# A change to a kernel

A Trainium2 kernel in raw Bass for eight cores. Each change is traced through the code before it is run; then its result is given, and at the end why.

## The inputs

From the reference program:

~~~python
kernel_name = 'mk_conv_preact_d2_conv_nchw256_r2_b7f186'
~~~

The reference program's inputs, by name, type and shape, before any split over the cores:

~~~text
x: float32 [16, 128, 56, 56]
L0_conv_ke_w: float32 [128, 16, 3, 3]
L0_conv_ke_g: float32 [128]
L0_conv_ke_b: float32 [128]
L0_conv_em1_w: float32 [64, 128, 1, 1]
L0_conv_em1_g: float32 [64]
L0_conv_em1_b: float32 [64]
L0_conv_em2_w: float32 [144, 32, 1, 1]
L0_conv_em2_bias: float32 [144]
L0_conv_gn_g: float32 [144]
L0_conv_gn_b: float32 [144]
L0_conv_c1_w: float32 [128, 64, 1, 1]
L0_conv_c1_g: float32 [128]
L0_conv_c1_b: float32 [128]
L0_conv_bn_g: float32 [128]
L0_conv_bn_b: float32 [128]
L0_conv_se1_w: float32 [64, 128, 1, 1]
L0_conv_se1_bias: float32 [64]
L0_conv_se_g: float32 [64]
L0_conv_se_b: float32 [64]
L0_conv_se2_w: float32 [256, 64, 1, 1]
L0_conv_se2_bias: float32 [256]
L1_conv_offset_w: float32 [18, 128, 3, 3]
L1_conv_offset_b: float32 [18]
L1_conv_deform_w: float32 [128, 128, 3, 3]
L1_conv_gn_gamma: float32 [128]
L1_conv_gn_beta: float32 [128]
~~~

## The kernel

This version passes the check below. Parts that the changes do not touch are left out, as marked.

~~~python
from contextlib import ExitStack
import numpy as np
import concourse.bass as bass
from concourse import mybir
from concourse.alu_op_type import AluOpType as ALU
ACT = mybir.ActivationFunctionType
F32 = mybir.dt.float32
F32R = mybir.dt.float32r
BF16 = mybir.dt.bfloat16
I32 = mybir.dt.int32
C = 128
CORES = 8
IMAGES = 2
HW = 56
PIX = HW * HW
PADW = HW + 2
TAPS = 9
ROWS = 8
CHUNKS = HW // ROWS
CPX = ROWS * HW
EPS = 1e-5
BN_SCALE = float(np.float32(1.0) / np.sqrt(np.float32(1.0 + EPS)))
HID = 64
SP = 8
KGROUPS = C // SP
REACH = 2
WIN = 11
TSTEP = WIN - 2 * (REACH + 1)
TILES = (HW - WIN) // TSTEP + 1
EDGE = WIN - REACH - 1
# ... lines 31 to 38 stand in the diff
CROWS = 5
OFFK = 3 * REP + CROWS
HAT_TAPS = 5
HAT_GROUPS = -(-TAPS // HAT_TAPS)
HAT_ONE = HAT_TAPS * WIN
HAT_LOW = 64
HAT_ROWS = HAT_LOW + HAT_ONE
OFF_ROUNDS = ((0, 1, 2, 3), (4, 5, 6))
QUARTER = 32
# ... lines 48 to 54 left out
SLOW_SRC = SLOW_ROWS * HW
# ... lines 56 to 80 left out
    at = tuple(range(n)) if last else SAMPLES_AT
    return [at.index(t)] if t in at else []
SAMPLES_AT = (0, 1, 3, 4, 6, 7)
BANDS = IMAGES * TILES
# ... lines 85 to 90 left out
HATS_AT = (2, 5)
# ... lines 92 to 95 left out
def new_chunks(order):
    need, seen = [], set()
    for s in range(TILES):
        rows = range(START[order[s]], START[order[s]] + SIZE[order[s]])
# ... lines 100 to 103 left out
NEW_CHUNKS = [new_chunks(order) for order in ORDERS]
def ring_uses():
# ... lines 106 to 111 left out
    for s in range(1, BANDS + 1):
        per = 1 if s < BANDS else 2
        for t in range(TAPS):
# ... lines 115 to 117 left out
            if s == BANDS and t in LAST_AT:
                k = LAST_AT.index(t)
                share(s, t, s - 1, 0, range(k * LAST_TAPS, (k + 1) * LAST_TAPS))
        uses[s][TAPS] += [("sample", s - 1, k) for k in pieces_at(band_of(s - 1), TAPS, s == BANDS)]
    share(BANDS, TAPS, BANDS - 1, 1, range(TAPS))
    return uses, work
def hats_at(g, t):
# ... lines 125 to 134 stand in the diff
TAP_ORDER = (0, 5, 6, 7, 8, 1, 2, 3, 4)
PAIR_FIRST, PAIR_SECOND = (1, 3), (2, 4)
PAIR_ADDED = (3, 5)
ADDS = TAPS - 1 - len(PAIR_FIRST)
# ... lines 139 to 153 left out
def work_order():
# ... lines 155 to 171 left out
    for s in range(CHUNKS + 2):
        conv, mixed = s < CHUNKS, 1 <= s <= CHUNKS
# ... lines 174 to 258 left out
ORDER_PLACE = {stage: i for i, stage in enumerate(ORDER_OF_WORK)}
SMALLS = ("x_mean", "w_mean", "rows", "hidden", "logits", "x1_mean", "d_mean", "far")
SMALL = {stage: i for i, stage in enumerate(stage for stage in ORDER_OF_WORK if stage[0] in SMALLS)}
ROOTS = ("x_scale", "w_scale", "x1_scale", "d_scale")
ROOT = {stage: i for i, stage in enumerate(stage for stage in ORDER_OF_WORK if stage[0] in ROOTS)}
# ... lines 264 to 270 stand in the diff
            if latest.get(b) is not None and latest[b] not in before:
                before.append(latest[b])
            latest[b] = use
            taken[b] = len(places)
        places[use] = banks, before
# ... lines 276 to 285 left out
    for stage, *at in ORDER_OF_WORK:
# ... lines 287 to 296 left out
        elif stage == "tap":
            n, c, p = at
            u = c * TAPS + p
            if n == 0:
                take(("tap", n, u), (1, 2, 5)[u % 3])
            else:
                take(("tap", n, u), u % 4 if step is None else side(step))
        elif stage == "off" and at[2] == 0:
            take(("off", *at[:2]), 4 + at[1] if at[0] == 0 else 7)
# ... lines 306 to 313 stand in the diff
            for i, p, taps in CONV_WORK[step][t]:
                if taps[0] == 0:
                    held.add(ring(("conv", i, p)))
                if taps[-1] == TAPS - 1:
                    b = places["conv", i, p][0][0]
# ... lines 319 to 323 left out
BANKS = bank_uses()
class Steps:
    def __init__(self, sem, per):
        self.sem, self.per = sem, per
    def value(self, image, k):
        return image * self.per + k
def build(nc, dram):
    x_d, out_d = dram["x"], dram["out"]
    ctx = ExitStack()
    with ctx:
        def sb(name, shape, dt=F32, scope=ctx):
            return scope.enter_context(nc.sbuf_tensor(name, shape, dt))
        def sem(name, per=0):
            s = ctx.enter_context(nc.semaphore(name))
            return Steps(s, per)
# ... lines 339 to 348 left out
        last_tap = slice(0, KGROUPS)
        inv_hi = sb("inv_hi", [C, TAPS, C], F32R)
        inv_lo = sb("inv_lo", [C, TAPS, C], F32R)
        off_w = sb("off_w", [C, TAPS, REP])
        def_w = sb("def_w", [C, TAPS, C])
        se1_w = sb("se1_w_sb", [C, HID])
# ... lines 355 to 362 stand in the diff
        idle = sb("idle", [C, 4])
        x_0 = sb("x_0", [C, PIX])
        x_1 = sb("x_1", [C, PIX])
        k_im = sb("k_im", [C, PIX])
# ... lines 367 to 391 left out
        far = sb("far", [C, IMAGES * rounds + 2])
# ... lines 393 to 396 left out
        with ExitStack() as early:
            stage = [sb(f"stage_{i}", [STAGED, QUARTERS, n * PADW], scope=early) for i, n in enumerate(staged_rows)]
            vp_0 = sb("vp_0", [C, PADW, PADW], scope=early)
            h_0 = sb("h_0", [C, PIX], F32R, scope=early)
# ... lines 401 to 407 stand in the diff
        xp_of = xp_0, xp
        vp_of = vp_0, vp
        h_of = h_0, h_im
        k_of = d_im, k_im
# ... lines 412 to 415 left out
        R_of = R_0, y_im[:, :].bitcast(BF16)[0:OFFK, 0:PIX]
# ... lines 417 to 432 left out
        pair = [ctx.enter_context(nc.psum_tensor(f"pair{i}", [C, 2, 512], F32)) for i in range(4)]
        bank = [pair[i // 2][:, i % 2, :] for i in range(8)]
# ... lines 435 to 492 left out
        off_mid = sem("off_mid", rounds)
        off_ready = sem("off_ready", rounds)
        off_moved = [sem(f"off_moved_{c}", 16 * 3) for c in range(CHUNKS)]
# ... lines 496 to 507 stand in the diff
        win_read = sem("win_read")
        slot_mm = sem("slot_mm")
        slot_read = sem("slot_read")
# ... lines 511 to 539 left out
        PROD_SLOTS = CHUNKS - len(PAIR_ADDED)
# ... lines 541 to 549 left out
        def s_of(g):
            return field_of(g)[0:SRC]
        def s_tap(q):
            return s_of(q // TAPS)[:, q % TAPS].rearrange("p r w -> p (r w)")
        def group(k):
            return range(WIN_TILES * k, min(WIN_TILES * (k + 1), TILES))
        def across(tiles):
            return slice(START[tiles[0]], START[tiles[-1]] + SIZE[tiles[-1]])
        def part_of(i, p):
            tiles = PARTS[i][p]
# ... lines 560 to 566 stand in the diff
                 (gn3[:], "gn3"), (gsel[:], "gsel"), (ident[:], "ident"), (ones[:], "ones"),
                 (se1_w[:], "se1_w"), (se2_w[:], "se2_w"), (off_w[:], "off_w"), (def_w[:], "def_w"),
                 (far_w[:], "far_w"), (slow_bias[:], "slow_bias")]
        EARLY_LOADS = 11
# ... lines 571 to 577 left out
        def of(n, i):
            first = n % IMAGES * 4 + i
# ... lines 580 to 590 left out
        def offsets_split(engine, ops, n, i, parts, rests):
            rows = len(OFF_ROUNDS[i]) * REP
# ... lines 593 to 596 left out
            ops.tensor_tensor(third, rest, second, ALU.subtract).then_inc(off_ready.sem, 1)
        block = ctx.enter_context(nc.Block())
        @block.sync
        def _(sp):
            def load_x(n):
                for i, (lo, hi) in enumerate(((0, HALF * CPX), (HALF * CPX, PIX))):
                    sp.dma_start(x_of[n][:, lo:hi], x_d[n][:, lo:hi]).then_inc(x_in[n][i].sem, 16)
            def stage_image(n):
                for g, (cs, b) in enumerate(zip(KE_GROUPS[n], KE_BUFFER[n])):
                    if g < 2:
                        sp.wait_ge(xp_ready.sem, xp_ready.value(n, g + 1))
                    if g >= 2:
                        sp.wait_ge(ke_mm.sem, ke_mm.value(n, KE_GROUPS[n][g - 2][-1] + 1))
                    elif n > 0:
                        before = max(i for i, used in enumerate(KE_BUFFER[n - 1]) if used == b)
                        sp.wait_ge(ke_mm.sem, ke_mm.value(n - 1, KE_GROUPS[n - 1][before][-1] + 1))
                    size = (len(cs) * ROWS + 2) * PADW - 2
                    for i in range(QUARTERS):
                        rows = xp_of[n][i * QUARTER:(i + 1) * QUARTER].rearrange("p h w -> p (h w)")
# ... lines 616 to 619 left out
            def load_coords(n):
                sp.wait_ge(r_cleared.sem, n + 1)
                sp.dma_start(R_of[n][3 * REP:OFFK, :], dram["coords"]).then_inc(coords_in.sem, 16)
            def move_offsets(n, parts, R):
                for i, cs in enumerate(OFF_ROUNDS):
                    sp.wait_ge(off_ready.sem, off_ready.value(n, i + 1))
                    for j, c in enumerate(cs):
# ... lines 627 to 632 stand in the diff
                    sp.wait_ge(y2_ready.sem, y2_ready.value(n, end))
                    sp.dma_start(out_d[index][:, at * CPX:end * CPX], d[:, at * CPX:end * CPX]).then_inc(out_stored.sem, 16)
                    at = end
            sp.dma_start(pair_avg[:], dram["pair_avg"]).then_inc(pair_in.sem, 16)
            load_x(0)
# ... lines 638 to 644 stand in the diff
                sp.dma_start(tile, dram[name]).then_inc(late_in.sem, 16)
# ... lines 646 to 651 stand in the diff
            sp.wait_ge(out_stored.sem, stored)
            sp.wait_ge(flag_set.sem, 1)
            with sp.If(sp.value_load(flag_i[0:1, 0:1], min_val=0, max_val=C) > 0):
                sp.dma_start(slow_sel, dram["slow_sel"]).then_inc(slow_in.sem, 16)
                for m in range(IMAGES):
                    move_offsets(IMAGES + m, parts_of[0], R_of[0])
                    store_out(IMAGES + m, d_im, m, (FINISH,))
                sp.wait_ge(out_stored.sem, stored + 16 * IMAGES)
        @block.gpsimd
        def _(pool):
            pool.memset(half_neg[:], -0.5).then_inc(pool_set.sem, 1)
            for im in PADDED:
                for edge in (0, PADW - 1):
                    pool.memset(im[:, edge, :], 0.0).then_inc(pool_set.sem, 1)
# ... lines 666 to 672 stand in the diff
                pool.tensor_tensor(rstd[:, of(n, kind)], var[:, of(n, kind)], half_neg[:], ALU.pow
                                   ).then_inc(gn_rstd.sem, 1)
            def take_wait(i):
# ... lines 676 to 685 left out
            def windows(g, k):
# ... lines 687 to 694 left out
                for j in range(len(group(k))):
                    last = pool.tensor_copy(
                        win[:, w % 2, j * SRC:(j + 1) * SRC].rearrange("p (r w) -> p r w", w=WIN),
                        xp1_of[d][:, y:y + WIN, x + TSTEP * j:x + TSTEP * j + WIN])
                last.then_inc(win_copied.sem, 1)
            def clear_offsets(n):
                pool.wait_ge(x1_moments_ready.sem, n + 1)
                pool.memset(R_of[n][0:3 * REP, :], 0.0).then_inc(r_cleared.sem, 1)
# ... lines 703 to 731 left out
            with pool.If(pool.value_load(flag_i[0:1, 0:1], min_val=0, max_val=C) > 0):
                for m in range(IMAGES):
                    root(m, slow_root(m), GN_X1)
                    pool.wait_ge(xp1_ready.sem, xp1_ready.value(IMAGES + m + 1, 0))
                    for k in range(SLOW_GROUPS):
# ... lines 737 to 740 left out
                        pool.tensor_copy(rows3(win[:, k % 2, 0:WIN_TILES * SLOW_SRC]),
                                         xp1[:, y:y + SLOW_ROWS * WIN_TILES, 1:1 + HW]).then_inc(slow_copied.sem, 1)
# ... lines 743 to 748 left out
        def _(act):
# ... lines 750 to 763 left out
            def k_relu(n, c):
# ... lines 765 to 770 left out
                nc.scalar.activation(chunk(k_of[n], c), bank[BANKS["ke", n, c][0][0]][:, 0:CPX], ACT.Relu, scale=bns[:, 0:1],
                                     bias=vec("ke_b"), accum_out=sums[:, 0, n, c:c + 1]).then_inc(k_ready.sem, 1)
            def v_scale(n, c):
                act.wait_ge(c1_mm.sem, c1_mm.value(n, c + 1))
                nc.scalar.activation(shifted(vp_of[n], 4, c), rows3(bank[BANKS["c1", n, c][0][0]][:, 0:CPX]), ACT.Identity,
                                     scale=bns[:, 1:2], bias=vec("c1_b")).then_inc(v_ready.sem, 1)
            def h_relu(n, c):
# ... lines 778 to 783 left out
                nc.scalar.activation(h_full[:, u % 2, :], z[HID:C], ACT.Relu, scale=bns[HID:C, 2:3],
                                     bias=vec("em1_b")[HID:C]).then_inc(h_read.sem, 1)
            def y_relu(n, c):
                act.wait_ge(added.sem, added.value(n, (c + 1) * ADDS))
                nc.scalar.activation(chunk(y_of[n], c), chunk(y_of[n], c), ACT.Relu, scale=bns[:, 3:4],
                                     bias=vec("bn_b"), accum_out=sums[:, 1, n, c:c + 1]).then_inc(y_ready.sem, 1)
            def y_scale(n, i):
                if i == 0:
                    act.wait_ge(att_chain.sem, att_chain.value(n + 1, 0))
                nc.scalar.activation(chunk(y_of[n], i), chunk(y_of[n], i), ACT.Copy, scale=att[:, 0:1]).then_inc(y_scaled.sem, 1)
            def offsets_first(n, i, place, parts):
                rows = len(OFF_ROUNDS[i]) * REP
                act.wait_ge(off_mm.sem, off_mm.value(n, i + 1))
                nc.scalar.activation(parts[0:rows, 0, i, :], place[0:rows, 0:CPX], ACT.Identity,
                                     bias=vec("offset_b", rows)).then_inc(off_hi.sem, 1)
            def read_sample(i, k):
# ... lines 800 to 802 left out
                act.wait_ge(slot_mm.sem, SLOT["sample", i, k] + 1)
                src = bank[BANKS["sample", i, k][0][0]][:, 0:nt * n]
                to = field_of(i)[:, t0:t0 + nt, :, across(tiles)]
                if len(tiles) == 1:
                    to = to.rearrange("p t r w -> p (t r) w")
                    src = src.rearrange("p (q w) -> p q w", w=SIZE[tiles[0]])
                else:
                    to = to.rearrange("p t r (j w) -> p j (t r) w", j=len(tiles))
                    src = src.rearrange("p (j q w) -> p j q w", j=len(tiles), w=SIZE[tiles[0]])
                nc.scalar.activation(to, src, ACT.Copy, scale=-1.0).then_inc(slot_read.sem, 1)
            def read_conv(i, p):
                b = band_of(i)
                cols, n = part_of(i, p)
                act.wait_ge(slot_mm.sem, SLOT["conv", i, p] + 1)
# ... lines 817 to 842 stand in the diff
                act.wait_ge(logit_ready.sem, n + 1)
                nc.scalar.activation(att[:, 4:6], att[:, 2:4], ACT.Exp).then_inc(exp_ready.sem, 1)
            def finish(n, i, d):
                act.wait_ge(d_scale.sem, n + 1)
                nc.scalar.activation(chunk(d, i), chunk(d, i), ACT.Relu, scale=shift[:, of(n, 2)], bias=shift[:, of(n, 3)]
# ... lines 848 to 872 left out
            with act.If(act.value_load(flag_i[0:1, 0:1], min_val=0, max_val=C) > 0):
                act.wait_ge(late_in.sem, N_LATE)
                for m in range(IMAGES):
# ... lines 876 to 878 left out
                    for c in range(CHUNKS):
                        for t in range(TAPS):
# ... lines 881 to 885 left out
                            nc.scalar.activation(slow_x[0:SLOW_SRC], slow_x[0:SLOW_SRC], ACT.Relu, scale=-1.0,
                                                 bias=1.0).then_inc(slow_hx.sem, 1)
                            for u in range(SLOW_CHUNKS):
                                if u >= 2:
                                    act.wait_ge(slow_s.sem, r * SLOW_CHUNKS + u - 1)
                                nc.scalar.activation(slow_y[0:SLOW_SRC, u % 2, :], bank[1][0:SLOW_SRC, 0:CPX], ACT.Abs,
                                                     bias=slow_bias[:, u:u + 1]).then_inc(slow_ay.sem, 1)
# ... lines 893 to 896 left out
                        nc.scalar.activation(chunk(d_im, c), bank[5][:, 0:CPX], ACT.Copy).then_inc(slow_dv.sem, 1)
# ... lines 898 to 901 left out
        def _(dve):
            def prepare():
                nc.vector.memset(far[:], 0.0).then_inc(vecs_set.sem, 1)
# ... lines 905 to 909 left out
                nc.vector.tensor_tensor(em2_lo[:], em2_w[:], em2_hi[:], ALU.subtract).then_inc(vecs_set.sem, 1)
# ... lines 911 to 983 left out
            def weights(n, part):
# ... lines 985 to 996 left out
                nc.vector.tensor_tensor(inv_lo[:, taps, :], w_full, inv_hi[:, taps, :], ALU.subtract).then_inc(w_ready.sem, 1)
            def tap(n, c, p):
# ... lines 999 to 1004 left out
                elif p in PAIR_SECOND:
                    if c:
                        dve.wait_ge(pair_ready.sem, pair_ready.value(n, (c - 1) * len(PAIR_ADDED) + PAIR_SECOND.index(p) + 1))
# ... lines 1008 to 1016 left out
                if p in PAIR_ADDED:
# ... lines 1018 to 1020 left out
                    nc.vector.tensor_tensor(first, first, prod(n, PROD_SLOTS + j), ALU.add).then_inc(pair_ready.sem, 1)
# ... lines 1022 to 1052 left out
            def x1_sum(n, i):
# ... lines 1054 to 1059 left out
                if i >= 2:
                    c = i - 2
                    dve.wait_ge(x1_ready.sem, x1_ready.value(n, c + 1))
                    last = nc.vector.bn_stats(st[:, c, :], chunk(x, c))
# ... lines 1064 to 1078 left out
            def offsets_rest(n, i, place, parts, rests):
                rows = len(OFF_ROUNDS[i]) * REP
                dve.wait_ge(off_hi.sem, off_hi.value(n, i + 1))
                nc.vector.scalar_tensor_tensor(rests[0:rows, i, :], place[0:rows, 0:CPX], vec("offset_b", rows), parts[0:rows, 0, i, :],
                                               ALU.add, ALU.subtract).then_inc(off_rest.sem, 1)
            def offsets_reach(n, i, parts):
                rows = len(OFF_ROUNDS[i]) * REP
# ... lines 1086 to 1088 left out
            def far_most():
                n = IMAGES * rounds
                dve.wait_ge(far_part.sem, n)
                chain(far_chain, 0)(nc.vector.tensor_reduce(far[:, n:n + 1], far[:, 0:n], AX, ALU.max))
                nc.vector.tensor_scalar(far[:, n + 1:n + 2], far[:, n:n + 1], float(REACH), None, ALU.is_ge
                                        ).then_inc(far_ready.sem, 1)
            def far_flag():
                i = SMALL["far",]
                dve.wait_ge(small_mm.sem, i + 1)
# ... lines 1098 to 1113 stand in the diff
                tiles = group(k)
                place = bank[BANKS["sources", w][0][0]]
                dve.wait_ge(win_mm.sem, w + 1)
                if g:
                    dve.wait_ge(slot_mm.sem, SLOT["sample", g - 1, last_piece(band_of(g - 1), tiles[-1])] + 1)
                nc.vector.tensor_copy(gT[:, tiles[0]:tiles[-1] + 1, :], place[0:SRC, 0:len(tiles) * C].rearrange(
                    "p (j c) -> p j c", c=C)).then_inc(win_read.sem, 1)
            def band_stats(g):
                d, s = divmod(g, TILES)
                b = band_of(g)
                dve.wait_ge(slot_read.sem, SLOT["conv", g, len(PARTS[g]) - 1] + 1)
# ... lines 1125 to 1139 stand in the diff
                    band_stats(g - 3)
                if g == BANDS and t == TAPS:
                    band_stats(g - 2)
                    band_stats(g - 1)
            def d_moments(n):
                dve.wait_ge(d_stats.sem, (n + 1) * TILES)
                moments(chain(d_chain, n), std[:], MV_D, d_moments_ready)
            def d_norm(n, i, j):
# ... lines 1148 to 1153 left out
                nc.vector.tensor_tensor(shift[:, of(n, 3)], vec("gn_beta"), tmp, ALU.subtract).then_inc(d_scale.sem, 1)
# ... lines 1155 to 1184 left out
            with dve.If(dve.value_load(flag_i[0:1, 0:1], min_val=0, max_val=C) > 0):
                for m in range(IMAGES):
                    dve.wait_ge(out_stored.sem, 16 * (sum(len(ends) for ends in OUT_PARTS) + m))
                    for c in range(CHUNKS):
                        got = nc.vector.bn_stats(st[:, c, :], chunk(x_of[m], c))
# ... lines 1190 to 1199 left out
                    for c in range(CHUNKS):
# ... lines 1201 to 1214 left out
                        nc.vector.bn_stats(std[:, c, :], bank[5][:, 0:CPX]).then_inc(slow_stats.sem, 1)
# ... lines 1216 to 1219 left out
        def _(pe):
            mm = nc.tensor.matmul
            def bank_free(*use):
                for kind, *at in BANKS[use][1]:
                    if kind in SMALLS:
                        pe.wait_ge(small_read.sem, SMALL[(kind, *at)] + 1)
# ... lines 1226 to 1231 left out
                    elif kind == "em2":
                        pe.wait_ge(em2_read.sem, em2_read.value(at[0], at[1] + 1))
                    elif kind == "tap":
                        pe.wait_ge(prod_ready.sem, prod_ready.value(at[0], at[1] + 1))
                    elif kind == "off":
                        pe.wait_ge(off_rest.sem, off_rest.value(at[0], at[1] + 1))
# ... lines 1238 to 1244 stand in the diff
                        pe.wait_ge(slot_read.sem, SLOT[(kind, *at)] + 1)
            def keep_clock(times, chunks=0):
                if chunks:
# ... lines 1248 to 1250 left out
            def group_mean(kind, ready, image):
                pe.wait_ge(ready.sem, image + 1)
                mm(small[:, 0:3], pair_avg[:], mv[:, kind, :], start=True, stop=True).then_inc(small_mm.sem, 1)
            def kernel_mean(n):
                pe.wait_ge(w_moments_ready.sem, n + 1)
                mm(small[:, 0:3], gsel[:], mvw[:], start=True, stop=False)
                mm(small[:, 0:3], gsel[last_tap], mvw2, start=False, stop=True).then_inc(small_mm.sem, 1)
            def kernel_rows(n, part):
                pe.wait_ge(diag_ready.sem, diag_ready.value(n, part + 1))
                mm(small[:, 0:3 * C], ones[:], diag[:, 3 * part:3 * part + 3, :].rearrange("p t c -> p (t c)"), start=True, stop=True
                   ).then_inc(small_mm.sem, 1)
            def ke(n, c, row):
# ... lines 1263 to 1269 left out
                for i in range(QUARTERS):
                    seen = stage[KE_BUFFER[n][g]][:, i, :].rearrange("p (h w) -> p h w", w=PADW)[:, top:top + ROWS, 0:HW]
                    last = mm(place[i * QUARTER:(i + 1) * QUARTER, 0:CPX], ke_w[:, i, row, :], seen,
                              start=row == 0, stop=row == COLS - 1)
                if row == COLS - 1:
                    last.then_inc(ke_mm.sem, 1)
# ... lines 1276 to 1280 left out
            def em1(n, c):
# ... lines 1282 to 1285 left out
                mm(o, em1_w[:, 1, :], chunk(k_of[n], c), start=False, stop=True).then_inc(em1_mm.sem, 1)
            def em2(n, c):
                bank_free("em2", n, c)
                pe.wait_ge(h_ready.sem, h_ready.value(n, c + 1))
                first, second = BANKS["em2", n, c][0]
                for o, cols in ((bank[first][:, 0:CPX], slice(0, C)), (bank[second][last_tap, 0:CPX], slice(C, None))):
                    mm(o, em2_hi[:, cols], chunk(h_of[n], c), start=True, stop=False)
                    last = mm(o, em2_lo[:, cols], chunk(h_of[n], c), start=False, stop=True)
                last.then_inc(em2_mm.sem, 1)
            def tap(n, c, p):
# ... lines 1296 to 1302 left out
                mm(place, inv_lo[:, TAP_ORDER[p], :], chunk(h_of[n], c), start=False, stop=True).then_inc(we_mm.sem, 1)
            def attention_hidden(n):
                pe.wait_ge(gap_ready.sem, n + 1)
                mm(small[0:HID, 0:1], se1_w[:], gap[:, 2:3], start=True, stop=True).then_inc(small_mm.sem, 1)
            def attention_logits(n):
                pe.wait_ge(t_ready.sem, n + 1)
                mm(small[:, 0:1], se2_w[:, 0, :], se_t[:, 1:2], start=True, stop=True)
                mm(small[:, 1:2], se2_w[:, 1, :], se_t[:, 1:2], start=True, stop=True).then_inc(small_mm.sem, 1)
            def offsets(n, i, t, x, place):
                if i == 0 and t == 0:
                    pe.wait_ge(xp1_ready.sem, xp1_ready.value(n + 1, 0))
                for j, c in enumerate(OFF_ROUNDS[i]):
                    last = mm(place[j * REP:(j + 1) * REP, 0:CPX], off_w[:, t, :], shifted(x, t, c),
                              start=t == 0, stop=t == TAPS - 1)
                if t == TAPS - 1:
                    last.then_inc(off_mm.sem, 1)
# ... lines 1319 to 1322 left out
            def samples(i, k):
# ... lines 1324 to 1328 left out
                for u, j in enumerate(tiles):
                    last = mm(bank[BANKS["sample", i, k][0][0]][:, u * n:(u + 1) * n], gT[:, j, :],
                              s_of(i)[:, t0:t0 + nt, :, across((j,))], start=True, stop=True)
                last.then_inc(slot_mm.sem, 1)
            def convolution(i, p, taps):
# ... lines 1334 to 1338 left out
                for t in taps:
                    last = mm(bank[BANKS["conv", i, p][0][0]][:, 0:n], def_w[:, t, :], field_of(i)[:, t, :, cols],
                              start=t == 0, stop=t == TAPS - 1)
                if taps[-1] == TAPS - 1:
                    last.then_inc(slot_mm.sem, 1)
            def transposes(g, k):
# ... lines 1345 to 1348 left out
                for j in range(len(group(k))):
                    last = nc.tensor.transpose(place[0:SRC, C * j:C * (j + 1)], win[:, w % 2, SRC * j:SRC * (j + 1)],
                                               ident[:])
                last.then_inc(win_mm.sem, 1)
            def distances(g, a):
# ... lines 1354 to 1378 stand in the diff
                if g and t == 0:
                    pe.wait_ge(p_ready.sem, g * TAPS)
                for kind, i, k in RING[g][t]:
                    if kind == "sample":
# ... lines 1383 to 1412 left out
            with pe.If(pe.value_load(flag_i[0:1, 0:1], min_val=0, max_val=C) > 0):
                pe.wait_ge(p_ready.sem, BANDS * TAPS)
                pe.wait_ge(slot_read.sem, len(SLOT))
                pe.wait_ge(win_read.sem, BANDS * WIN_GROUPS)
                pe.wait_ge(slow_in.sem, 16)
                for m in range(IMAGES):
# ... lines 1419 to 1423 left out
                    for k in range(SLOW_GROUPS):
# ... lines 1425 to 1427 left out
                        for u in range(WIN_TILES):
                            last = nc.tensor.transpose(bank[6][0:SLOW_SRC, C * u:C * (u + 1)],
                                                       win[:, k % 2, SLOW_SRC * u:SLOW_SRC * (u + 1)], ident[:])
                        last.then_inc(slow_win.sem, 1)
                    for c in range(CHUNKS):
                        for t in range(TAPS):
# ... lines 1434 to 1440 left out
                            last.then_inc(slow_bc.sem, 1)
# ... lines 1442 to 1448 left out
                        last.then_inc(slow_conv.sem, 1)
# ... lines 1450 to 1453 left out
def layouts(a):
# ... lines 1455 to 1462 left out
        first = g * per % QUARTER
# ... lines 1464 to 1488 left out
    given = {"offset_b": ob, "em2_bias_a": kb[:C], "em2_bias_b": kb[C:], "se2_bias0": a["se2_bias"][0::2],
             "se2_bias1": a["se2_bias"][1::2], "em1_g": np.tile(a["em1_g"], 2), "em1_b": np.tile(a["em1_b"], 2)}
# ... lines 1491 to 1498 left out
def constants():
# ... lines 1500 to 1512 left out
    def selection(rows, sy, sx):
        s = np.zeros((OFFK, AXES, TAPS, len(sy)), f)
        for a, src in enumerate((sy, sx)):
            for t in range(TAPS):
                for p in range(3):
                    s[p * REP + a * TAPS + t, a, t] = 1.0
# ... lines 1519 to 1537 stand in the diff
    p = np.arange(SLOW_SRC)
    d["slow_sel"] = selection(3, p // HW, p % HW)
    d["slow_bias"] = np.tile(-SLOW_ROWS * np.arange(SLOW_CHUNKS, dtype=f), (SLOW_SRC, 1))
    return d
def kernel(**inputs):
    import concourse.bacc as bacc
    from concourse.bass_utils import run_bass_kernel_spmd as run
    x = np.ascontiguousarray(inputs["x"])
    assert x.shape[0] == CORES * IMAGES
    a = {name.split("_conv_")[1]: np.asarray(v) for name, v in inputs.items() if name != "x"}
# ... lines 1548 to 1557 stand in the diff
    return np.concatenate([r.results[core]["out"] for core in range(CORES)]).reshape(x.shape)
~~~

## The check

Each version is built for the chip and then run in the instruction-level simulator with its race detector on. The run must end, and the outputs must be finite and agree with the reference within bounds. A version can fail by a data race, a semaphore race, a deadlock, NaN or inf, wrong values, a read of memory that it has not written, or a refusal by the build. The simulator fills memory that was never written with NaN and refuses most reads of bytes that still belong to an earlier tile.

## Change 1, to the kernel above

~~~diff
--- before.py
+++ after.py
@@ -31,8 +31,8 @@
 SRC = WIN * WIN
 START = [0] + [EDGE + TSTEP * i for i in range(TILES - 2)] + [HW - EDGE]
 SIZE = [EDGE] + [TSTEP] * (TILES - 2) + [EDGE]
-ORDERS = ([*range(TILES - 4), TILES - 1, *range(TILES - 4, TILES - 1)], [1, 2, 0, *range(3, TILES - 2), TILES - 1, TILES - 2])
-FIELDS = 3
+ORDERS = ([*range(TILES - 2), TILES - 1, TILES - 2], [1, 2, 0, *range(3, 6), TILES - 1, *range(6, TILES - 1)])
+FIELDS = 4
 AXES = 2
 OFFCH = AXES * TAPS
 REP = 32
@@ -125,10 +125,11 @@
     if g == BANDS or t == TAPS:
         return []
     q = g * TAPS + t
-    first = [("dist", g, a) for a in range(AXES)] + [("hats", q)] if q % (TILES * TAPS) == 0 else []
+    first = [("dist", g, 1), ("dist", g + 1, 1), ("dist", g, 0), ("hats", q)] if q % (TILES * TAPS) == 0 else []
     ahead = [("hats", q + 1)] if (q + 1) % (TILES * TAPS) else []
-    if t in HATS_AT and (g + 1) % TILES:
-        ahead += [("dist", g + 1, HATS_AT.index(t))]
+    for a, lead in ((0, 1), (1, 2)):
+        if t == HATS_AT[a] and g % TILES + lead < TILES:
+            ahead += [("dist", g + lead, a)]
     return first + ahead
 RING, CONV_WORK = ring_uses()
 SLOT = {use: i for i, use in enumerate(use for step in RING for at in step for use in at)}
@@ -264,7 +265,6 @@
 def bank_uses():
     places, latest, taken, held = {}, {}, {}, set()
     beside_deform = [0]
-    beside_hats = [0]
     def take(use, *banks):
         before = []
         for b in banks:
@@ -306,8 +306,7 @@
         elif stage == "step":
             step, t = at
             for use in hats_at(step, t):
-                take(use, 2 * (beside_hats[0] % 2), 2 * (beside_hats[0] % 2) + 1)
-                beside_hats[0] += 1
+                take(use, *((use[1] % 2,) if use[0] == "hats" else (2, 3)))
             for use in RING[step][t]:
                 if use[0] == "sample":
                     ring(use)
@@ -355,8 +354,8 @@
         se2_w = sb("se2_w_sb", [HID, 2, C])
         vecs = sb("vecs", [C, len(VECS)])
         gn3 = sb("gn3", [C, 3, TAPS])
-        far_w = sb("far_w", [OFFK, AXES, HAT_GROUPS, HAT_ROWS], BF16)
-        hat_w = sb("hat_w", [HAT_ROWS, AXES, HAT_TAPS, SRC], F32R)
+        far_w = sb("far_w", [OFFK, HAT_GROUPS * HAT_ROWS + TAPS * WIN], BF16)
+        hat_w = sb("hat_w", [HAT_ROWS, HAT_TAPS, SRC], F32R)
         slow_bias = sb("slow_bias", [SLOW_SRC, SLOW_CHUNKS])
         bns = sb("bns", [C, 6])
         half_neg = sb("half_neg", [C, 1])
@@ -401,7 +400,8 @@
             xp_0 = sb("xp_0", [C, PADW, PADW], scope=early)
         fields = sb("fields", [C, s_edge + (FIELDS - 1) * s_mid])
         R_0 = sb("R_0", [OFFK, PIX], BF16)
-        far_of = [sb(f"far_{i}", [HAT_ROWS, AXES, HAT_GROUPS, rows * HW], F32R) for i, rows in enumerate((EDGE, TSTEP))]
+        far_of = [sb(f"far_{i}", [HAT_ROWS, HAT_GROUPS, rows * HW], F32R) for i, rows in enumerate((EDGE, TSTEP))]
+        hats_x = [sb(f"hats_x_{i}", [TAPS * WIN, rows * HW]) for i, rows in enumerate((EDGE, TSTEP))]
         gT = sb("gT", [SRC, TILES, C])
         win = sb("win", [C, 2, WIN_TILES * SRC])
         x_of = x_0, x_1
@@ -496,12 +496,16 @@
         far_part = sem("far_part")
         bc_mm = sem("bc_mm")
         far_mm = sem("far_mm")
+        far_x_mm = sem("far_x_mm")
+        far_x_abs = sem("far_x_abs")
+        hats_x_made = sem("hats_x_made")
+        hats_x_stored = sem("hats_x_stored")
+        hats_x_in = sem("hats_x_in", 16 * WIN)
         far_hi = sem("far_hi")
         far_first = sem("far_first")
         far_low = sem("far_low")
         hat_w_in = sem("hat_w_in")
         hat_w_set = sem("hat_w_set")
-        hx_ready = sem("hx_ready")
         p_ready = sem("p_ready")
         win_copied = sem("win_copied")
         win_mm = sem("win_mm")
@@ -560,7 +564,9 @@
             return across(tiles), SIZE[band_of(i)] * sum(SIZE[j] for j in tiles)
         def far_hats(g):
             assert g % 2 == 0 or SIZE[band_of(g)] == TSTEP
-            return far_of[g % 2][:, :, :, 0:columns(g)]
+            return far_of[g % 2][:, :, 0:columns(g)]
+        def lines_x(g):
+            return dram["hats"][g % 2][0:WIN * TAPS * columns(g)]
         def columns(g):
             return SIZE[band_of(g)] * HW
         LOADS = [(vecs[:], "vecs"), (ke_w[:], "ke_w"), (c1_w[:], "c1_w"), (em1_w[:], "em1_w"), (em2_w[:], "em2_w"),
@@ -627,6 +633,19 @@
                         for a in range(3):
                             sp.dma_start(R[a * REP:a * REP + OFFCH, c * CPX:(c + 1) * CPX], parts[j * REP:j * REP + OFFCH, a, i, :]
                                          ).then_inc(off_moved[c].sem, 16)
+            def store_hats(g):
+                sp.wait_ge(hats_x_made.sem, g + 1)
+                if g >= 2:
+                    sp.wait_ge(hats_x_in.sem, hats_x_in.value(g - 1, 0))
+                sp.dma_start(lines_x(g).rearrange("(m n) -> m n", m=WIN * TAPS), hats_x[g % 2][:, 0:columns(g)]
+                             ).then_inc(hats_x_stored.sem, 16)
+            def spread_hats(g):
+                sp.wait_ge(hats_x_stored.sem, 16 * (g + 1))
+                if g >= FIELDS:
+                    sp.wait_ge(slot_mm.sem, SLOT["conv", g - FIELDS, 0] + 1)
+                to = s_of(g).rearrange("p t r w -> p (t r w)")
+                for r in range(WIN):
+                    sp.dma_start(to[r * WIN:(r + 1) * WIN], lines_x(g).rearrange("(c n) -> c n", c=WIN)).then_inc(hats_x_in.sem, 16)
             def store_out(n, d, index, ends):
                 at = 0
                 for end in ends:
@@ -638,7 +657,7 @@
             for tile, name in LOADS[:EARLY_LOADS]:
                 sp.dma_start(tile, dram[name]).then_inc(consts_in.sem, 16)
             load_x(1)
-            sp.dma_start(k_im[0:HAT_ROWS, 0:AXES * HAT_TAPS * SRC], dram["hat_w"]).then_inc(hat_w_in.sem, 16)
+            sp.dma_start(k_im[0:HAT_ROWS, 0:HAT_TAPS * SRC], dram["hat_w"]).then_inc(hat_w_in.sem, 16)
             stage_image(0)
             stage_image(1)
             for tile, name in LOADS[EARLY_LOADS:]:
@@ -646,6 +665,11 @@
             for n in range(IMAGES):
                 load_coords(n)
                 move_offsets(n, parts_of[n], R_of[n])
+                store_hats(n * TILES)
+                for g in range(n * TILES, (n + 1) * TILES):
+                    spread_hats(g)
+                    if g + 1 < (n + 1) * TILES:
+                        store_hats(g + 1)
             for n in range(IMAGES):
                 store_out(n, d_of[n], n, OUT_PARTS[n])
             stored = 16 * sum(len(ends) for ends in OUT_PARTS)
@@ -666,7 +690,7 @@
                     pool.memset(im[:, 1:HW + 1, edge:edge + 1], 0.0).then_inc(pool_set.sem, 1)
             pool.wait_ge(pool_set.sem, N_POOL)
             pool.wait_ge(hat_w_in.sem, 16)
-            pool.tensor_copy(hat_w[:].rearrange("p a t s -> p (a t s)"), k_im[0:HAT_ROWS, 0:AXES * HAT_TAPS * SRC]
+            pool.tensor_copy(hat_w[:].rearrange("p t s -> p (t s)"), k_im[0:HAT_ROWS, 0:HAT_TAPS * SRC]
                              ).then_inc(hat_w_set.sem, 1)
             def root(n, i, kind):
                 pool.wait_ge(gn_var.sem, i + 1)
@@ -817,26 +841,25 @@
                 nc.scalar.activation(rows3(d_of[i // TILES])[:, START[b]:START[b] + SIZE[b], cols],
                                      bank[BANKS["conv", i, p][0][0]][:, 0:n].rearrange("p (r w) -> p r w", r=SIZE[b]),
                                      ACT.Copy).then_inc(slot_read.sem, 1)
-            def distances(g, a):
-                act.wait_ge(far_mm.sem, g * AXES + a + 1)
-                both = pair[BANKS["dist", g, a][0][0] // 2][0:HAT_ROWS, :, 0:columns(g)]
-                nc.scalar.activation(far_hats(g)[:, a], both, ACT.Abs).then_inc(far_hi.sem, 1)
-                act.wait_ge(far_hi.sem, g * AXES + a + 1)
+            def distances_y(g):
+                act.wait_ge(far_mm.sem, g + 1)
+                both = pair[BANKS["dist", g, 0][0][0] // 2][0:HAT_ROWS, :, 0:columns(g)]
+                nc.scalar.activation(far_hats(g), both, ACT.Abs).then_inc(far_hi.sem, 1)
+                act.wait_ge(far_hi.sem, g + 1)
                 nc.scalar.activation(both[HAT_LOW:HAT_ROWS], both[HAT_LOW:HAT_ROWS], ACT.Abs).then_inc(far_first.sem, 1)
-            def hat_x(q):
-                act.wait_ge(bc_mm.sem, q + 1)
-                nc.scalar.activation(s_tap(q), bank[BANKS["hats", q][0][0]][0:SRC, 0:columns(q // TAPS)], ACT.Relu, scale=-1.0
-                                     ).then_inc(hx_ready.sem, 1)
+            def hats_of_x(g):
+                act.wait_ge(far_x_mm.sem, g + 1)
+                lines = bank[BANKS["dist", g, 1][0][0]][0:TAPS * WIN, 0:columns(g)]
+                nc.scalar.activation(lines, lines, ACT.Abs).then_inc(far_x_abs.sem, 1)
+                act.wait_ge(far_x_abs.sem, g + 1)
+                if g >= 2:
+                    act.wait_ge(hats_x_stored.sem, 16 * (g - 1))
+                nc.scalar.activation(hats_x[g % 2][:, 0:columns(g)], lines, ACT.Relu, scale=-1.0, bias=1.0
+                                     ).then_inc(hats_x_made.sem, 1)
             def step(g, t):
-                far = [use[1:] for use in hats_at(g, t) if use[0] == "dist"]
-                if g < BANDS and t < TAPS and (g * TAPS + t) % (TILES * TAPS) == 0:
-                    for use in far:
-                        distances(*use)
-                    far = []
-                if g < BANDS and t < TAPS:
-                    hat_x(g * TAPS + t)
-                for use in far:
-                    distances(*use)
+                for kind, *use in hats_at(g, t):
+                    if kind == "dist":
+                        (hats_of_x if use[1] else distances_y)(use[0])
                 for kind, i, k in RING[g][t]:
                     (read_sample if kind == "sample" else read_conv)(i, k)
             def exponentials(n):
@@ -1098,16 +1121,17 @@
                 nc.vector.tensor_copy(flag_f[:], small[0:1, 0:1]).then_inc(small_read.sem, 1)
                 dve.wait_ge(small_read.sem, i + 1)
                 nc.vector.tensor_copy(flag_i[:], flag_f[:]).then_inc(flag_set.sem, 1)
-            def distances_low(g, a):
-                dve.wait_ge(far_first.sem, g * AXES + a + 1)
-                first = BANKS["dist", g, a][0][0]
-                low = far_hats(g)[HAT_LOW:HAT_ROWS, a]
-                nc.vector.tensor_tensor(low, pair[first // 2][HAT_LOW:HAT_ROWS, :, 0:columns(g)], low, ALU.subtract
+            def distances_low(g):
+                dve.wait_ge(far_first.sem, g + 1)
+                low = far_hats(g)[HAT_LOW:HAT_ROWS]
+                nc.vector.tensor_tensor(low, pair[BANKS["dist", g, 0][0][0] // 2][HAT_LOW:HAT_ROWS, :, 0:columns(g)], low, ALU.subtract
                                         ).then_inc(far_low.sem, 1)
             def product(q):
                 to = s_tap(q)
-                dve.wait_ge(hx_ready.sem, q + 1)
-                nc.vector.scalar_tensor_tensor(to, bank[BANKS["hats", q][0][1]][0:SRC, 0:columns(q // TAPS)], 0.0, to,
+                if q % TAPS == 0:
+                    dve.wait_ge(hats_x_in.sem, hats_x_in.value(q // TAPS + 1, 0))
+                dve.wait_ge(bc_mm.sem, q + 1)
+                nc.vector.scalar_tensor_tensor(to, bank[BANKS["hats", q][0][0]][0:SRC, 0:columns(q // TAPS)], 0.0, to,
                                                ALU.min, ALU.mult).then_inc(p_ready.sem, 1)
             def sources(g, k):
                 w = WIN_GROUPS * g + k
@@ -1125,15 +1149,15 @@
                 nc.vector.bn_stats(std[:, s, :], d_of[d][:, START[b] * HW:(START[b] + SIZE[b]) * HW]).then_inc(d_stats.sem, 1)
             def step(g, t):
                 q = g * TAPS + t
-                far = [use[1:] for use in hats_at(g, t) if use[0] == "dist"]
-                if g < BANDS and t < TAPS and q % (TILES * TAPS) == 0:
-                    for use in far:
-                        distances_low(*use)
-                    far = []
+                low = [use[1] for use in hats_at(g, t) if use[0] == "dist" and use[2] == 0]
+                for ahead in low:
+                    if ahead == g:
+                        distances_low(g)
                 if g < BANDS and t < TAPS:
                     product(q)
-                for use in far:
-                    distances_low(*use)
+                for ahead in low:
+                    if ahead > g:
+                        distances_low(ahead)
                 if g < BANDS and t in window_read_at(g):
                     sources(g, window_read_at(g).index(t))
                 if t == STATS_AT and g >= 3:
@@ -1238,7 +1262,7 @@
                     elif kind == "hats":
                         pe.wait_ge(p_ready.sem, at[0] + 1)
                     elif kind == "dist":
-                        pe.wait_ge(far_low.sem, at[0] * AXES + at[1] + 1)
+                        pe.wait_ge((hats_x_made if at[1] else far_low).sem, at[0] + 1)
                     elif kind == "sources":
                         pe.wait_ge(win_read.sem, at[0] + 1)
                     else:
@@ -1354,25 +1378,27 @@
                 d, s = divmod(g, TILES)
                 at, n = START[band_of(g)] * HW, columns(g)
                 bank_free("dist", g, a)
-                if g == 0 and a == 0:
+                if g == 0 and a:
                     pe.wait_ge(hat_w_set.sem, 1)
-                if s == 0:
+                if s == 0 and a:
                     pe.wait_ge(coords_in.sem, 16 * (d + 1))
-                for c in NEW_CHUNKS[d][s]:
-                    pe.wait_ge(off_moved[c].sem, off_moved[c].value(d + 1, 0))
-                first = BANKS["dist", g, a][0][0]
-                for k in range(HAT_GROUPS):
-                    last = mm(pair[first // 2][0:HAT_ROWS, k, 0:n], far_w[:, a, k, :], R_of[d][:, at:at + n], start=True, stop=True)
-                last.then_inc(far_mm.sem, 1)
+                if a:
+                    for c in NEW_CHUNKS[d][s]:
+                        pe.wait_ge(off_moved[c].sem, off_moved[c].value(d + 1, 0))
+                    mm(bank[BANKS["dist", g, a][0][0]][0:TAPS * WIN, 0:n], far_w[:, HAT_GROUPS * HAT_ROWS:], R_of[d][:, at:at + n],
+                       start=True, stop=True).then_inc(far_x_mm.sem, 1)
+                else:
+                    for k in range(HAT_GROUPS):
+                        last = mm(bank[BANKS["dist", g, a][0][k]][0:HAT_ROWS, 0:n], far_w[:, k * HAT_ROWS:(k + 1) * HAT_ROWS],
+                                  R_of[d][:, at:at + n], start=True, stop=True)
+                    last.then_inc(far_mm.sem, 1)
             def hats(q):
                 g, t = divmod(q, TAPS)
                 bank_free("hats", q)
                 if t == 0:
-                    pe.wait_ge(far_low.sem, (g + 1) * AXES)
-                for a in reversed(range(AXES)):
-                    got = mm(bank[BANKS["hats", q][0][1 - a]][0:SRC, 0:columns(g)], hat_w[:, a, t % HAT_TAPS, :],
-                             far_hats(g)[:, a, t // HAT_TAPS], start=True, stop=True)
-                got.then_inc(bc_mm.sem, 1)
+                    pe.wait_ge(far_low.sem, g + 1)
+                mm(bank[BANKS["hats", q][0][0]][0:SRC, 0:columns(g)], hat_w[:, t % HAT_TAPS, :], far_hats(g)[:, t // HAT_TAPS],
+                   start=True, stop=True).then_inc(bc_mm.sem, 1)
             def step(g, t):
                 for use in hats_at(g, t):
                     (distances if use[0] == "dist" else hats)(*use[1:])
@@ -1519,19 +1545,22 @@
                 s[3 * REP, a, t] = (t // 3 if a == 0 else t % 3) - 1 - src
                 s[3 * REP + rows + a, a, t] = 1.0
         return s.reshape(OFFK, OFFCH, len(sy)).astype(bf)
-    far_w = np.zeros((OFFK, AXES, HAT_GROUPS, HAT_ROWS), f)
-    hat_w = np.zeros((HAT_ROWS, AXES, HAT_TAPS, SRC), f)
+    far_w = np.zeros((OFFK, HAT_GROUPS * HAT_ROWS + TAPS * WIN), f)
+    hat_w = np.zeros((HAT_ROWS, HAT_TAPS, SRC), f)
+    def distance(a, t, columns):
+        for part in range(3):
+            far_w[part * REP + a * TAPS + t, columns] = 1.0
+        far_w[3 * REP, columns] = (t // 3 if a == 0 else t % 3) - 1 - np.arange(WIN)
+        far_w[3 * REP + 1 + a, columns] = 1.0
     p = np.arange(SRC)
-    for a, at in enumerate((p // WIN, p % WIN)):
-        for t in range(TAPS):
-            group, k = divmod(t, HAT_TAPS)
-            for first in (0, HAT_LOW):
-                rows = slice(first + k * WIN, first + (k + 1) * WIN)
-                far_w[[part * REP + a * TAPS + t for part in range(3)], a, group, rows] = 1.0
-                far_w[3 * REP, a, group, rows] = (t // 3 if a == 0 else t % 3) - 1 - np.arange(WIN)
-                far_w[3 * REP + 1 + a, a, group, rows] = 1.0
-                hat_w[first + k * WIN + at, a, k, p] = 1.0
-    far_w[3 * REP, :, :, HAT_ONE] = 1.0
+    for t in range(TAPS):
+        group, k = divmod(t, HAT_TAPS)
+        for first in (0, HAT_LOW):
+            rows = first + k * WIN
+            distance(0, t, group * HAT_ROWS + rows + np.arange(WIN))
+            hat_w[rows + p // WIN, k, p] = 1.0
+        distance(1, t, HAT_GROUPS * HAT_ROWS + t + TAPS * np.arange(WIN))
+    far_w[3 * REP, HAT_ONE:HAT_GROUPS * HAT_ROWS:HAT_ROWS] = 1.0
     hat_w[HAT_ONE] = -1.0
     d["far_w"] = far_w.astype(bf)
     d["hat_w"] = hat_w.reshape(HAT_ROWS, -1)
@@ -1548,10 +1577,11 @@
     shared = layouts(a)
     images = x.reshape(CORES, IMAGES, C, PIX)
     shapes = {"x": images[0], **shared}
-    nc = bacc.Bacc("TRN2", target_bir_lowering=False, num_devices=1)
+    nc = bacc.Bacc("TRN2", target_bir_lowering=False, num_devices=1, dynamic_dma_scratch_size=8192)
     dram = {n: nc.dram_tensor(f"in_{n}", v.shape, mybir.dt.from_np(v.dtype), kind="ExternalInput").ap()
             for n, v in shapes.items()}
     dram["out"] = nc.dram_tensor("out", (IMAGES, C, PIX), F32, kind="ExternalOutput").ap()
+    dram["hats"] = nc.dram_tensor("hats", (2, WIN * TAPS * EDGE * HW), F32, kind="Internal").ap()
     build(nc, dram)
     given = [{f"in_{n}": v for n, v in {"x": images[core], **shared}.items()} for core in range(CORES)]
     r = run(nc, given, core_ids=list(range(CORES)))
~~~

### Trace

1. Hunks in order.
- ORDERS and FIELDS=4: band order and number of field slots.
- hats_at: x distances lead by two bands, y by one.
- bank_uses: hats on bank q % 2, dist on banks 2 and 3.
- far_w, hat_w reshaped; far_of halved; hats_x added.
- Semaphores far_x_mm, far_x_abs, hats_x_made, hats_x_stored, hats_x_in (176 per band) replace hx_ready.
- far_hats drops an axis; lines_x names DRAM "hats", slot g % 2.
- SP: store_hats, spread_hats, a per-image loop, a smaller hat_w load.
- Pool: hat_w copy reshaped.
- ACT: distances_y, hats_of_x, new step.
- DVE: distances_low, product, step.
- PE: bank_free, distances, hats.
- Constants: new far_w and hat_w. Builder: scratch of 8192, Internal DRAM tensor.

2. Orders. TSTEP = 11 - 6 = 5, TILES = 10, EDGE = 8, SRC = 121. Order 0 is 0..7, 9, 8, with edge bands at g = 0 and 8. Order 1 is 1, 2, 0, 3, 4, 5, 9, 6, 7, 8, with edge bands at g = 12 and 16. All are even, so `assert g % 2 == 0 or SIZE[...] == TSTEP` holds. All are also multiples of 4, which fits one large slot in `s_edge + (FIELDS - 1) * s_mid`. The body of field_of is left out.

3. hats_at. At g=0, t=0 the list is dist(0,1), dist(1,1), dist(0,0), hats 0, hats 1. At t=2 comes dist(1,0), at t=5 dist(2,1). For g=4: dist(5,0), dist(6,1). For g=8: t=2 gives dist(9,0), while the x lead reaches 10 and stops. At g=10 it restarts with dist(10,1), dist(11,1), dist(10,0). Each axis is therefore visited in ascending g, so counts of g+1 on far_mm, far_x_mm, hats_x_made and far_low name the right band.

4. Banks 2 and 3. dist(1,1) waits hats_x_made >= 1, dist(0,0) waits >= 2, dist(1,0) waits far_low >= 1, dist(2,1) waits far_low >= 2. ACT's in-place Abs waits far_x_mm. The Relu waits far_x_abs and its increment frees the bank. On the y side far_low follows far_first, which follows far_hi. The hats alternate banks 0 and 1, freed by p_ready. No two engines meet there. Other users of these banks that bank_uses places pass through take; side() is left out.

5. Are operands legal? The x matmul is [101, 99] against [101, 448], one bank. ACT reads PSUM partitions 0..98 and writes fp32 PSUM, then SBUF. DVE product takes one PSUM and one SBUF tensor, both from partition 0. distances_low has both inputs at partition 64. All legal.

6. Values. The x row is t + 9c. Store writes DRAM row-major over 99 rows; reading as `(c n)` gives row c the columns (t, n). Destination partition r*11 + c matches x = p % 11. far_w columns start at 238, with t + 9*arange(11), which matches. The constant columns 55:238:119 are 55 and 174, one per group, and `hat_w[HAT_ONE] = -1.0` gives |dy| - 1. The product min(|dy| - 1, 0) * relu(1 - |dx|) is negative, and read_sample scales it by -1. Correct.

7. Space, per partition. fields grows by 9*280*4 = 10080. far_of falls from 11648 to 5824. hats_x adds 1792 + 1120 = 2912. far_w falls by 278, hat_w by 2420. Net is about +4470, against 8192 bytes released from scratch. No Pool DMA stands in the printed lines. The total cannot be formed, but the change gives more than it takes.

8. Reuse of far_of: distances_y(g+2) follows far_mm of dist(g+2,0) at step g+1, t=2, after all hats of g in PE order, and matmuls complete in order. hats_x[g % 2] is rewritten after `hats_x_stored >= 16 * (g - 1)`, that is, the store of g-2. Can two stores be in flight and spoil that? store(g+1) follows spread(g), which waited 16*(g+1). Closed: stores are serial.

9. Field reuse: spread(g) waits for conv(g-4, 0), the last reader of that slot; only the final band appears to have a second part. band_stats(g - 3) shows conv g-3 is ready during step g, so product g cannot be starved. SP blocks move_offsets(1) behind spread(9), whose needs lie in image 0's bands, so no cycle appears.

10. Now the count on hats_x_in. Each of 11 DMAs in spread_hats increments by 16, so band g ends at 176*(g+1). SP's order is store(0), spread(0), store(1), spread(1), store(2). What wait on hats_x_in separates spread(0) from spread(1)? `store_hats(1)` has g < 2, so there is no wait on hats_x_in. spread(1) waits `hats_x_stored >= 32`, which speaks of stores, and g < FIELDS skips slot_mm. ACT made hats_x(1) at the very first step without any product. So no wait on hats_x_in separates the 352 increments that the 22 DMAs of these two bands make on one semaphore.

11. The waits: product(0) has `hats_x_in >= 176`. Ten DMAs of spread(0) plus one of spread(1) also give 176. The Trainium skill's DMA page says completion is not FIFO per issuing engine, and that two DMAs in flight on one semaphore can satisfy the earlier wait early, hence one semaphore per slot.

12. store(2) waits `hats_x_in.value(1, 0)` = 176 on SP, after spread(1) was issued, so that wait is ambiguous too. In the middle, store(6) waits 176*5 while spread(5) is already queued, so bands 4 and 5 mix. For product(45), waiting 1056, spread(6) needs stored(6), and store(6) needs only bands up to 4. conv(2) says nothing of spread(5). Never closed. At the image end, spread(9) is followed by image 1's offsets, which wait on no hats_x_in; store(10) waits 1584 with spread(9) issued.

13. Is the pattern already accepted in the printed code? off_moved is one semaphore per chunk, x_in one per piece, pair_in and hat_w_in stand apart, while late_in and the final out_stored are waited at totals. None of these shows a partial count over overlapping loads.

14. Weighing: arithmetic, banks, bounds and reuse come out sound. The first fault expected is the wait on hats_x_in, which increments of two bands' DMAs can meet, from product(0) and store(2) onward. It would be reported as a semaphore race, with a data race on fields as its shadow. It is missed only if the detector takes one queue's DMAs to complete in order.

Verdict before the run: it fails with a semaphore race (chance of passing: 27 in 100).

### Result

The version failed with a semaphore race.

~~~text
SemaphoreRace: SP (I-247) increments semaphore 180:hats_x_in from 176 to 192 and is not ordered after DVE (I-10380)'s wait for it >= 176, which can be met by SP (I-233) (incremented it to 16), SP (I-234) (incremented it to 32), SP (I-235) (incremented it to 48), SP (I-236) (incremented it to 64), SP (I-237) (incremented it to 80), SP (I-238) (incremented it to 96), SP (I-239) (incremented it to 112), SP (I-240) (incremented it to 128), SP (I-241) (incremented it to 144), SP (I-242) (incremented it to 160), SP (I-243) (incremented it to 176) and also by SP (I-234) (incremented it to 32), SP (I-235) (incremented it to 48), SP (I-236) (incremented it to 64), SP (I-237) (incremented it to 80), SP (I-238) (incremented it to 96), SP (I-239) (incremented it to 112), SP (I-240) (incremented it to 128), SP (I-241) (incremented it to 144), SP (I-242) (incremented it to 160), SP (I-243) (incremente
~~~

## Trying a fix

Steps 10 to 12 found it: I-233 to I-243 are spread_hats(0), I-10380 is product(0)'s wait for 176, and I-247 lies in spread_hats(1). Neighbouring bands get separate counts; two suffice, since store_hats(g) already waits for band g-2. That wait moves too.

~~~diff
--- before.py
+++ after.py
@@ -501,5 +501,5 @@
         hats_x_made = sem("hats_x_made")
         hats_x_stored = sem("hats_x_stored")
-        hats_x_in = sem("hats_x_in", 16 * WIN)
+        hats_x_in = [sem(f"hats_x_in_{i}", 16 * WIN) for i in range(2)]
         far_hi = sem("far_hi")
         far_first = sem("far_first")
@@ -637,5 +637,5 @@
                 sp.wait_ge(hats_x_made.sem, g + 1)
                 if g >= 2:
-                    sp.wait_ge(hats_x_in.sem, hats_x_in.value(g - 1, 0))
+                    sp.wait_ge(hats_x_in[g % 2].sem, hats_x_in[g % 2].value(g // 2, 0))
                 sp.dma_start(lines_x(g).rearrange("(m n) -> m n", m=WIN * TAPS), hats_x[g % 2][:, 0:columns(g)]
                              ).then_inc(hats_x_stored.sem, 16)
@@ -646,5 +646,6 @@
                 to = s_of(g).rearrange("p t r w -> p (t r w)")
                 for r in range(WIN):
-                    sp.dma_start(to[r * WIN:(r + 1) * WIN], lines_x(g).rearrange("(c n) -> c n", c=WIN)).then_inc(hats_x_in.sem, 16)
+                    sp.dma_start(to[r * WIN:(r + 1) * WIN], lines_x(g).rearrange("(c n) -> c n", c=WIN)
+                                 ).then_inc(hats_x_in[g % 2].sem, 16)
             def store_out(n, d, index, ends):
                 at = 0
@@ -1130,5 +1131,6 @@
                 to = s_tap(q)
                 if q % TAPS == 0:
-                    dve.wait_ge(hats_x_in.sem, hats_x_in.value(q // TAPS + 1, 0))
+                    g = q // TAPS
+                    dve.wait_ge(hats_x_in[g % 2].sem, hats_x_in[g % 2].value(g // 2 + 1, 0))
                 dve.wait_ge(bc_mm.sem, q + 1)
                 nc.vector.scalar_tensor_tensor(to, bank[BANKS["hats", q][0][0]][0:SRC, 0:columns(q // TAPS)], 0.0, to,
~~~

Band g now counts to 176 * (g // 2 + 1) on its parity's semaphore. Band g+2 is issued only after store_hats(g+2) has seen that total, so its increments follow the counted ones, and the DRAM slot is rewritten only after its reads. The patch costs one more semaphore, whose room cannot be totalled from the printed lines. A fault hidden behind the first one, such as fields written early over left-out early tensors, is the larger risk. Chance of passing: 76 in 100.

The patched version passed the check.

The run confirms the cause: with one count for even bands and one for odd, the version passes the check, though it was not run on a chip. The patch cures the fault. It keeps the overlap of neighbouring bands and gives up only one more semaphore. The single `hats_x_stored` can stay, because `spread_hats` waits out each store before the next is issued. The early writes to `fields`, a risk resting on left-out lines, raised no fault.

## Why change 1 failed

The deciding rule is in the Trainium skill's DMA page: completion is not FIFO per issuing engine, so two DMAs in flight on one semaphore can pass an earlier wait early. Before the change, ACT wrote these hats itself, and `hx_ready` rose by one per tap, in ACT's order, so no such partial count existed.

The trace in hindsight. The trace forecast the failure rightly, and for the right cause. Step 10 decided it, and step 11 gave the arithmetic. The wait before store(2), in step 12, is the same fault, and the patched version mends it as well.

Step 12 goes too far with "Never closed" and with its example at the image end. `store_hats(10)` waits for `hats_x_made` >= 11, which needs dist(10,1) on PE. PE issues that after hats of band 9 whose banks were freed by `p_ready`, hence after product(81) waited for 1760, the full count of spreads 0 to 9. So spread(9) has landed before store(10) is issued, and its wait for 1584 is harmless. The race in the earlier bands does not depend on this.

Steps 2, 4 and 9 rested partly on left-out lines: the field_of body, side(), and the guess about a second part. The patched version passed, so space, banks, values and slot reuse held in the simulator. Stale data itself was not shown by any run.

To carry over. When a change issues successive batches of DMAs on one semaphore with a partial-count wait per batch, check that something orders the next batch's increments after that wait, or after the increments that it counts. A wait on a different semaphore by the issuing queue helps only if it carries one of these two orders.
